# A change to a kernel

A Trainium2 kernel in raw Bass. Each change is traced through the code before it is run; then its result is given, and at the end why.

## The inputs

From the reference program:

~~~python
kernel_name = 'mk_flamingo_gated_d2_seqx_r2_f53e9f'
~~~

The reference program's inputs, by name, type and shape:

~~~text
x: float32 [8, 512, 512]
ctx_1024: float32 [8, 120, 512]
mask_BxS2_ik0: int32 [8, 120]
g_xattn: float32 [2]
g_ffn: float32 [2]
L0_xattn_W_q: float32 [512, 512]
L0_xattn_W_k: float32 [512, 512]
L0_xattn_W_v: float32 [512, 512]
L0_xattn_W_o: float32 [512, 512]
L0_ffn_Wc: float32 [512, 32, 4]
L0_ffn_bc: float32 [32, 4]
L0_ffn_W1: float32 [32, 4, 512, 32]
L0_ffn_b1: float32 [32, 4, 32]
L0_ffn_W2: float32 [32, 4, 512, 32]
L0_ffn_b2: float32 [32, 4, 512]
L1_xattn_Wq: float32 [512, 512]
L1_xattn_bq: float32 [512]
L1_xattn_Wk: float32 [512, 512]
L1_xattn_bk: float32 [512]
L1_xattn_Wv: float32 [512, 512]
L1_xattn_bv: float32 [512]
L1_xattn_Wo: float32 [512, 512]
L1_xattn_bo: float32 [512]
L1_ffn_W_r: float32 [512, 512]
L1_ffn_W_k: float32 [512, 512]
L1_ffn_W_v: float32 [512, 512]
L1_ffn_mu_r: float32 [512]
L1_ffn_mu_k: float32 [512]
~~~

## The kernel

This version passes the check below. Parts that the changes do not touch are left out, as marked.

~~~python
from collections import namedtuple
from contextlib import ExitStack
import concourse.bass as bass
import numpy as np
from concourse import mybir
ALU = mybir.AluOpType
ACT = mybir.ActivationFunctionType
AX = mybir.AxisListType
F32 = mybir.dt.float32
F32R = mybir.dt.float32r
I32 = mybir.dt.int32
P = 128
B, T, D = 8, 512, 512
S2 = 120
H, DK = 16, 32
C = D // P
NT = T // P
HJ = P // DK
ES, EF, G = 128, 32, 32
NG = B * T // G
GB = T // G
GT = P // G
NTILE = B * NT
# ... lines 24 to 30 left out
def f(ap):
    return ap.bitcast(F32)
EARLY_BYTES = 56800
KB = 1024
X_SPAN = 24 * KB + 32
# ... lines 36 to 45 left out
FFN_ROOMS = [("a1_wqh", (0, 16 * KB), "f_wh0 f_wl0"), ("a1_pr", (0, 16 * KB), "f_wh1 f_wl1"),
# ... lines 47 to 51 left out
             ("a1_pvs", (0, 4 * KB), "f_tmp"), ("e_b1", (0, 400), "f_mu f_gate f_stats f_mv f_mark f_ve f_rstd")]
HALF = B // 2
# ... lines 54 to 61 stand in the diff
Prepared = namedtuple("Prepared", "load_x load_weight load_constants high_parts low_parts tanh_gate power first_token "
                                  "mixes_low transposed mixes_high norm_first mixes_first transposes banks_back")
class Place:
    def __init__(self, nc, start, end):
        self.nc, self.here, self.end, self.at = nc, start, end, {}
    def __call__(self, name, shape, dt=F32):
        at = -(-self.here // 32) * 32
        self.here = at + 4 * int(np.prod(shape[1:]))
        assert self.here <= self.end, (name, self.here - self.end)
        self.at[name] = at
        return self.nc.alloc_sbuf_tensor_at(name, shape, dt, offset=at)
    def over(self, name, shape, other, dt=F32):
        return self.nc.alloc_sbuf_tensor_at(name, shape, dt, offset=self.at[other])
class Steps:
    def __init__(self, eng, sem, base=0):
        self.eng, self.sem, self.base, self.n = eng, sem, base, 0
# ... lines 78 to 80 left out
    def link(self, ins):
        self.count(ins)
        self.eng.wait_ge(self.sem, self.base + self.n)
# ... lines 84 to 97 left out
def three_passes(pe, out, lhs, rhs, ready=None):
    for c in range(C):
# ... lines 100 to 102 left out
        pe.matmul(out, ah, bh, start=(c == 0), stop=False)
# ... lines 104 to 110 stand in the diff
    w_hl = [(sb(f"kv_wh{i}", [P, C, D], F32R), sb(f"kv_wl{i}", [P, C, D], F32R)) for i in range(3)]
# ... lines 112 to 117 left out
    kh, kl = sb("kv_kh", [P, NK, HALF], F32R), sb("kv_kl", [P, NK, HALF], F32R)
    vo, bvm = sb("kv_vo", [S2, NV, D + 1]), sb("kv_bvm", [S2, 2, D])
    bk, bv = sb("kv_bk", [P, C]), sb("kv_bv", [S2, D])
# ... lines 121 to 128 stand in the diff
    w_in = [sem(f"kv_w_in{i}") for i in range(4)]
    hi_done, lo_done = sem("kv_hi_done"), sem("kv_lo_done")
    k_hi, k_lo, v_done = sem("kv_k_hi"), sem("kv_k_lo"), sem("kv_v_done")
# ... lines 132 to 139 stand in the diff
        units += [(1, "k", u), (1, "v", u - 2)]
    units += [(1, "v", 6), (1, "v", 7)]
    assert sorted(units) == [(lay, kind, u) for lay in range(2) for kind in "kv" for u in range(8)]
# ... lines 143 to 151 stand in the diff
    def stand_in(kind, u):
        return u - 1 if kind == "k" and u else 7 if kind == "v" and u == 5 else None
    def sync(sp):
        def load_w(i):
# ... lines 156 to 164 stand in the diff
            sp.wait_ge(k_lo, n + 1)
            sp.dma_start(kh_d[lay][rows, cols], f(kh[:, n % NK, :])).then_inc(k_st[n % NK], 16)
            sp.dma_start(kl_d[lay][rows, cols], f(kl[:, n % NK, :])).then_inc(k_st[n % NK], 16)
# ... lines 168 to 183 left out
        for n, (lay, kind, u) in enumerate(units):
# ... lines 185 to 190 left out
            elif not lay:
# ... lines 192 to 203 stand in the diff
            if n == 18:
# ... lines 205 to 211 stand in the diff
                following.load_output_weight(sp)
        for i in range(NK):
# ... lines 214 to 221 stand in the diff
        steps.link(pool.memset(vo[:, :, D:D + 1], 1.0))
# ... lines 223 to 232 stand in the diff
                pool.wait_ge(held_done, 1)
# ... lines 234 to 237 left out
                pool.tensor_tensor(kept[:, k], kraw[:, k], held[:, half * HALF:(half + 1) * HALF],
                                   ALU.mult).then_inc(kept_done, 1)
            j = norm_after(n)
# ... lines 241 to 246 stand in the diff
            for c in range(C):
                act.activation(wh[SLOT[i]][:, c], raw[SLOT[i]][:, c], ACT.Copy).then_inc(hi_done, 1)
# ... lines 249 to 257 left out
        for n, (lay, kind, u) in enumerate(units):
# ... lines 259 to 267 left out
            elif kind == "k":
                act.wait_ge(bias_in, 32)
                act.wait_ge(full[n % NB], n // NB + 1)
                if u >= NK:
# ... lines 272 to 294 stand in the diff
        def low_parts(hi, lo, whole, before):
            for c in range(C):
                dve.wait_ge(hi_done, before + c + 1)
                dve.tensor_tensor(lo[:, c], whole[:, c], f(hi[:, c]), ALU.subtract).then_inc(lo_done, 1)
# ... lines 299 to 323 left out
        def norm(j):
# ... lines 325 to 331 left out
            for t in range(NT):
                ins = dve.bn_aggr(mv[:, t, :], stats[:, t, :])
# ... lines 334 to 340 stand in the diff
        for n, (lay, kind, u) in enumerate(units):
# ... lines 342 to 347 left out
            if kind == "k" and not lay:
                dve.wait_ge(k_hi, u + 1)
                if u >= NK:
# ... lines 351 to 379 stand in the diff
            if n:
# ... lines 381 to 394 left out
            else:
                cols = slice(u * S2, (u + 1) * S2)
                last = three_passes(pe, bank[n % NB][0:S2, :],
# ... lines 398 to 405 stand in the diff
    return Engines(sync, gpsimd, scalar, vector, tensor), banks_read
# ... lines 407 to 409 left out
        self.before = {name: at for place in before for name, at in place.at.items()}
# ... lines 411 to 414 left out
        for of, (skip, size), names in self.rooms:
# ... lines 416 to 420 left out
    def over(self, name, shape, other, dt=F32):
        return self.nc.alloc_sbuf_tensor_at(name, shape, dt, offset=self.at[other])
class Uses:
    def __init__(self, before, turn, last, after=(), first=None):
        self.before, self.turn, self.last, self.after = before, turn, last, after
        self.first = turn if first is None else first
    def n(self, i, kind, k):
        known = i is None or isinstance(i, int)
        names = {None: self.before, 0: self.first, B - 1: self.last, B: self.after}.get(i, self.turn) \
            if known else self.turn
        at = [x for x, name in enumerate(names) if name == kind][k]
        if i is None:
            return at
        at += len(self.before)
        if known and i == 0:
            return at
        if known and i == B:
            return at + len(self.first) + len(self.turn) * (B - 2) + len(self.last)
        return i * len(self.turn) + (at + len(self.first) - len(self.turn))
def attention(nc, lay, io, early, late, sem, eight, after, front=None):
    route, merge = lay == 0, lay == 1
# ... lines 442 to 451 stand in the diff
        V = Uses(["ln1"] + ["q"] * 2, ["pv"] * C + ["q"] * 2 + ["o"] * 2, ["pv"] * C + ["o"] * 2)
        W = Uses(["merge"] * 2 + ["ln1"] + ["q"] * 2, ["merge"] * 2 + ["q"] * 2 + ["o"] * 2, ["o"] * 2)
        TB = Uses(["merge"] * 2 + ["ln1"] + ["max"] * 8 + ["mt"], ["merge"] * 2 + ["mt"], [])
    M = Uses([] if route else ["ln1"] + ["max"] * 8, ["sum"], ["sum"])
    XS = 3 if merge else 2
    TQ = T // 4
    WV = (("w", W), ("v", V))
    TW = (("t", TB), ("w", W))
    MT = (("m", M), ("t", TB))
    FOUR = (*TW, ("v", V), ("m", M))
    n_ = lambda s: f"a{lay}_{s}"
    shapes = dict(
        wqh=([P, C, D], F32R), wql=([P, C, D], F32R), woh=([P, C, D], F32R), wol=([P, C, D], F32R),
        kl=([P, C, S2], F32R), mpick=([P, C, S2], F32R), kbd=([P, C, HJ * S2], F32R), vals=([S2, D + 1], F32),
        pick=([S2, C, C, DK], F32), bc=([P, C, C, P], F32R), mx=([P, NT, HJ, DK], F32), ident=([P, P], F32),
        mhalf=([P, NT], F32), gate=([P, 2], F32), part=([P, 1], F32), stats=([P, NT, 6], F32), mv=([P, NT, 2], F32),
# ... lines 468 to 474 stand in the diff
    small = "ident mhalf gate part stats mv mark ve rstd"
    tile = {}
    def allot(place, these):
        for n in these.split():
# ... lines 479 to 486 stand in the diff
    wqh, wql, woh, wol, kl, mpick, kbd, v, pick, bc, mx, ident, mhalf, gate, part, stats, mv, mark, ve, rstd, qh, ql, \
        xth, xtl, pr, ath, atl, pvs, mt, rs, rx, xn, xs = (tile[n] for n in (
# ... lines 489 to 491 left out
    if merge:
# ... lines 493 to 507 stand in the diff
    full, free = {k: sem(n_("full_" + k)) for k in names}, {k: sem(n_("free_" + k)) for k in names}
    x_in, x_st = sem(n_("x_in")), sem(n_("x_st"))
    k_in, kbd_in, v_in = sem(n_("k_in")), sem(n_("kbd_in")), sem(n_("v_in"))
# ... lines 511 to 513 left out
    const = sem(n_("const"))
    e_hi, e_lo, gated = sem(n_("e_hi")), sem(n_("e_lo")), sem(n_("gated"))
    ve_done, rstd_done = sem(n_("ve_done")), sem(n_("rstd_done"))
    xt_hi, q_hi, a_hi, a_lo = (sem(n_(s)) for s in ("xt_hi", "q_hi", "a_hi", "a_lo"))
# ... lines 518 to 524 stand in the diff
        bo_gated, bo_added, sums_done = sem(n_("bo_gated")), sem(n_("bo_added")), sem(n_("sums_done"))
        rp_in, permb_in = [sem(n_(f"rp_in{t}")) for t in range(NT)], sem(n_("permb_in"))
# ... lines 527 to 532 stand in the diff
        with eng.Fori(begin, B - last) as i:
            turn(i)
        for i in range(B - last, B):
            turn(i)
    rows = lambda w: w.rearrange("(c p) n -> p c n", p=P)
# ... lines 538 to 545 stand in the diff
# ... lines 546 to 552 left out
        of = 0 if isinstance(j, int) and j < HALF else 1
        src = io["rp"][of].rearrange("u (c j a t) s d -> (u c) s j t a d", c=2, a=GT, t=NT)
# ... lines 555 to 565 left out
    def load_weights(sp):
        load_query_weight(sp)
        sp.dma_start(raw_c[:, :, :], rows(io["wc"])).then_inc(w_in[2], 16)
        load_gates(sp)
        sp.dma_start(bcol[:, :], io["bc"].rearrange("(p a) -> p a", a=1)).then_inc(c_in, 16)
# ... lines 571 to 577 stand in the diff
        steps = Steps(pool, fchain, CONST_STEPS[n][0] if n in CONST_STEPS else 0)
# ... lines 579 to 620 left out
        steps = Steps(pool, fchain, CONST_STEPS[0][1] - 1)
# ... lines 622 to 650 left out
    def output_weights_high(act):
        act.wait_ge(w_in[1], 16)
        for c in range(C):
            act.activation(woh[:, c], raw_o[:, c], ACT.Copy).then_inc(w_hi[1], 1)
    def low_parts(eng, i):
        hi, lo, raw = ((wqh, wql, raw_q), (woh, wol, raw_o))[i]
# ... lines 657 to 693 stand in the diff
# ... lines 694 to 719 left out
    def stored(eng):
        eng.wait_ge(xn_st, 16 * B)
        eng.wait_ge(x_st, 16 * B)
        eng.wait_ge(perm_st, 16 * B)
# ... lines 724 to 732 stand in the diff
            load_output_weight(sp)
        def store_normed(i):
            sp.dma_start(tokens(io["xn_out"][i - 1]), xn[:, :, :]).then_inc(xn_st, 16)
# ... lines 736 to 741 left out
        def turn(i):
# ... lines 743 to 750 left out
            if merge and last:
# ... lines 752 to 760 left out
                sp.wait_ge(full["s3"], S.n(i, "bc", 0) + 1)
                after[0].load_weight(sp, 2)
            if tail:
# ... lines 764 to 772 stand in the diff
# ... lines 773 to 805 left out
        if route:
# ... lines 807 to 814 left out
            sp.wait_ge(perm_st, 16 * B)
        sp.wait_ge(x_st, 16 * B)
    def gpsimd(pool):
# ... lines 818 to 823 stand in the diff
            pool.tensor_tensor(rstd[:, :], ve[:, :], mhalf[:, :], ALU.pow).then_inc(rstd_done, 1)
# ... lines 825 to 841 left out
        def turn(i):
# ... lines 843 to 856 left out
# ... lines 857 to 862 stand in the diff
                after[0].mixes_low(pool, 0, 1)
# ... lines 864 to 874 stand in the diff
                act.activation(xth[:, c], bank[k][:, :], ACT.Copy).then_inc(xt_hi, 1)
# ... lines 876 to 896 left out
        if route:
            act.wait_ge(c_in, 16 * 4)
# ... lines 899 to 904 stand in the diff
# ... lines 905 to 911 left out
            def values(g):
                act.wait_ge(full["v"], V.n(i, "pv", g) + 1)
# ... lines 914 to 926 stand in the diff
# ... lines 927 to 939 left out
# ... lines 940 to 946 stand in the diff
# ... lines 947 to 960 left out
            if tail:
# ... lines 962 to 967 stand in the diff
# ... lines 968 to 970 left out
        def behind(act, p):
            if p == 20:
                act.wait_ge(front.cleared, 1)
            if p == 22:
                act.wait_ge(w_in[2], 16)
                act.activation(b2h[:, :], b2[:, :], ACT.Copy).then_inc(e_hi, 1)
                act.wait_ge(c_in, 16 * 3)
                act.activation(gate[:, :], gate[:, :], ACT.Tanh).then_inc(gated, 1)
# ... lines 979 to 992 stand in the diff
# ... lines 993 to 1002 left out
    def vector(dve, step_of=None):
        steps = Steps(dve, dchain)
# ... lines 1005 to 1023 left out
        def merged(steps, i, j, t):
# ... lines 1025 to 1029 left out
            dve.scalar_tensor_tensor(out=xt, in0=bank[k][:, :], scalar=gate[:, 1:2], in1=xt,
# ... lines 1031 to 1037 stand in the diff
                dve.tensor_tensor(xtl[:, c], bank[k][:, :], f(xth[:, c]), ALU.subtract)\
                   .then_inc(free[k], 1)
# ... lines 1040 to 1073 left out
        def behind(dve, p):
# ... lines 1075 to 1085 left out
            if p == MERGE_AT:
# ... lines 1087 to 1089 left out
                variance(steps, 0, ins)
# ... lines 1091 to 1097 stand in the diff
                maxima(None, MAXIMA_AT.index(p))
# ... lines 1099 to 1120 left out
        def turn(i):
            last, tail = last_turn(i), route and not first_turn(i)
# ... lines 1123 to 1134 stand in the diff
                for t in range(NT):
                    ins = merged(steps, i, j, t)
                variance(steps, j, ins)
                if first_turn(i):
# ... lines 1139 to 1145 stand in the diff
                after[0].norm_first(dve)
# ... lines 1147 to 1189 left out
        if route:
# ... lines 1191 to 1195 left out
                after[0].evict_dve(dve, 0, s, [a for a in range(4) if not after[0].on_act(s, a)])
# ... lines 1197 to 1210 stand in the diff
                last.then_inc(full[k], 1)
        def second_norm(i, cs):
            pe.wait_ge(normed, NT * i)
            for c in cs:
                k, uses = TW[c % 2]
                pe.wait_ge(free[k], uses.n(i, "ln2", c // 2))
                for t in range(NT):
                    last = pe.transpose(bank[k][:, t * P:(t + 1) * P], xn[:, t, c * P:(c + 1) * P],
                                        ident[:, :])
# ... lines 1220 to 1227 stand in the diff
        def queries(i, m):
# ... lines 1229 to 1335 left out
        def turn(i):
# ... lines 1337 to 1368 left out
                ins.then_inc(full[k], 1)
# ... lines 1370 to 1377 stand in the diff
                pe.wait_ge(free["t"], TB.n(B - 2, "mt", 0) + 1)
                pe.wait_ge(free["w"], W.n(B - 2, "o", 1) + 1)
                after[0].transposes(pe, None, (0, 1))
# ... lines 1381 to 1388 stand in the diff
# ... lines 1389 to 1460 left out
        for k, uses in WV:
            pe.wait_ge(free[k], uses.n(B - 1, "o", 1) + 1)
    if merge:
# ... lines 1464 to 1471 stand in the diff
# ... lines 1472 to 1480 left out
    chosen = sb["weights"]("e_chosen", [P, NTILE, ES])
# ... lines 1482 to 1489 left out
    x_in = [[sem(f"e_x_in{i}{q}") for q in range(4)] for i in range(2)]
# ... lines 1491 to 1517 left out
        sp.dma_start(chosen[:, tiles], io["chosen"][:, tiles]).then_inc(chosen_in[q], 16)
# ... lines 1519 to 1723 left out
    def turned(i, c):
        if i is None:
            return TURN_BANK[c % 2], c // 2
        return TURN_BANK[c], i + 2 if c < 2 else 3 * i + 1
# ... lines 1728 to 1732 left out
    mu, gate = tile("f_mu", [P, 2, C]), tile("f_gate", [P, 1])
    x4 = tile("f_x4", [P, 4, NT, D])
    xn = tile("f_xn", [P, NT, D])
    stats, mv = tile("f_stats", [P, NT, 6]), tile("f_mv", [P, NT, 2])
    mark = tile("f_mark", [P, 1])
    ve, rstd = tile("f_ve", [P, NT]), tile("f_rstd", [P, NT])
# ... lines 1739 to 1742 left out
    kh, kl = tile("f_kh", [P, C, T], F32R), tile("f_kl", [P, C, T], F32R)
    th, tmp = tile("f_th", [P, NT, D]), tile("f_tmp", [P, 2, D])
    bank = {k: eight[i] for k, i in BANK.items()}
    full, free = {k: sem(k + "_full") for k in BANK}, {k: sem(k + "_free") for k in BANK}
    w_in, c_in, x_in, x_st = [sem(f"f_w_in{i}") for i in range(3)], sem("f_c_in"), sem("f_x_in"), sem("f_x_st")
    w_hi, w_lo = [sem(f"f_w_hi{i}") for i in range(3)], [sem(f"f_w_lo{i}") for i in range(3)]
    const, gated = sem("f_const"), sem("f_gated")
    ve_done, rstd_done, xn_done = sem("f_ve_done"), sem("f_rstd_done"), sem("f_xn_done")
# ... lines 1751 to 1900 left out
        steps = Steps(dve, dchain, LN_STEPS + C)
# ... lines 1902 to 1962 left out
def build(nc, a, out):
    def dram(name, shape, dt=F32):
        return nc.dram_tensor(name, shape, dt).ap()
    N = B * S2
    kh_d = [dram(f"s_kh{i}", (D, N)) for i in range(2)]
# ... lines 1968 to 1978 stand in the diff
                  bq=a["bq"], bo=a["bo"], kh=kh_d[1], kl=kl_d[1], v=v_d[1], x_out=x3_d, perm=perm_d, rp=rp_d,
                  b2=a["b2"])
    third = dict(w=[a["wk"], a["wr"], a["wv"]], mu=[a["mu_k"], a["mu_r"]], gate=a["g_ffn"][1:2], x=x3_d, out=out)
    with ExitStack() as ctx:
        eight = [ctx.enter_context(nc.psum_tensor(f"b{i}", [P, 512], F32)) for i in range(8)]
        sem = Semaphores(nc)
        base, split, top = nc.sbuf_base, nc.sbuf_base + EARLY_BYTES, nc.sbuf_top
# ... lines 1986 to 1988 left out
        ex, begun, front = experts(nc, spaces, sem, eight, dict(
            chosen=chosen_d, xn=xn_d.rearrange("b (t p) d -> (b t) p d", p=P), w1=a["w1"], b1=a["b1"], w2=a["w2"],
            rp=rp_d), behind)
        mine = len(sem.held)
# ... lines 1993 to 1999 stand in the diff
        behind.append(prologue)
        last_tiles = Tiles(nc, [*spaces.values(), *tiles.places.values()], FFN_ROOMS)
        ffn, prepared = feed_forward(nc, last_tiles, sem, eight, ident, mhalf, third)
# ... lines 2003 to 2041 left out
def kernel(**inputs):
# ... lines 2043 to 2045 left out
    columns = lambda a: a.reshape(C, P).T
# ... lines 2047 to 2053 stand in the diff
        w1=by_use(g["L0_ffn_W1"]).transpose(1, 0, 2).reshape(D, ES * EF),
# ... lines 2055 to 2061 left out
        tie=np.linspace(0.0, 1e-6, G, dtype=np.float32),
# ... lines 2063 to 2071 left out
~~~

## The check

Each version is built for the chip and then run in the instruction-level simulator with its race detector on. The run must end, and the outputs must be finite and agree with the reference within bounds. A version can fail by a data race, a semaphore race, a deadlock, NaN or inf, wrong values, a read of memory that it has not written, or a refusal by the build. The simulator fills memory that was never written with NaN and refuses most reads of bytes that still belong to an earlier tile.

## Change 1, to the kernel above

~~~diff
--- before.py
+++ after.py
@@ -54,8 +54,8 @@
 Engines = namedtuple("Engines", "sync gpsimd scalar vector tensor")
 LN_STEPS = 4
 MERGE_AT, NORM_AT, QUERIES_AT, MAXIMA_AT, ROWS_AT = 39, 40, (42, 44, 47, 51), (45, 49, 53, 55), 57
-Ahead = namedtuple("Ahead", "load_weights load_first load_output_weight constants query_weights_high first_norm_high "
-                            "first_norm_low first_norm_turned")
+Ahead = namedtuple("Ahead", "load_weights load_first load_output_weight constants first_norm query_weights_high first_norm_high "
+                            "first_norm_low")
 Begun = namedtuple("Begun", "load_ahead gather evict_act evict_dve on_act chosen")
 Behind = namedtuple("Behind", "load act dve pe")
 Front = namedtuple("Front", "cleared half_written written groups_read spare_banks banks")
@@ -104,7 +104,7 @@
         pe.matmul(out, ah, bl, start=False, stop=False)
         last = pe.matmul(out, al, bh, start=False, stop=(c == C - 1))
     return last
-def keys_and_values(nc, sb, sem, bank, ctx_t, weights, biases, mask, mask_t, x, kh_d, kl_d, v_d, xn_d, following):
+def keys_and_values(nc, sb, sem, bank, ctx_t, weights, biases, mask, mask_t, x, kh_d, kl_d, v_d, norms_d, following):
     N = B * S2
     HALF = N // 2
     NB, NK, NV, NX = 4, 3, 4, 3
@@ -121,8 +121,7 @@
     mcol_i, vm = sb("kv_mcol_i", [S2, B], I32), sb("kv_vm", [S2, B])
     share, empty, mean = sb("kv_share", [P, B]), sb("kv_empty", [P, B]), sb("kv_mean", [P, 2, B // 2])
     stats, mv, mark = sb("kv_stats", [P, NT, 6]), sb("kv_mv", [P, NT, 2]), sb("kv_mark", [P, 1])
-    ve, less, mhalf = sb("kv_ve", [P, NT]), sb("kv_less", [P, NT]), sb("kv_mhalf", [P, NT])
-    rstd, shift = sb("kv_rstd", [P, 2, NT]), sb("kv_shift", [P, 2, NT])
+    ve, mhalf, norms = sb("kv_ve", [P, NT]), sb("kv_mhalf", [P, NT]), sb("kv_norms", [P, B, 2, NT])
     xb = sb("kv_xb", [P, NX, NT, D])
     full = [sem(f"kv_full{i}") for i in range(NB)]
     ctx_in, bias_in = [sem(f"kv_ctx_in{c}") for c in range(C)], sem("kv_bias_in")
@@ -132,8 +131,8 @@
     k_st, v_st = [sem(f"kv_k_st{i}") for i in range(NK)], [sem(f"kv_v_st{i}") for i in range(NV)]
     mask_in, held_done, vm_done = sem("kv_mask_in"), sem("kv_held_done"), sem("kv_vm_done")
     k_raw, kept_done, k_new, bvm_done = sem("kv_k_raw"), sem("kv_kept_done"), sem("kv_k_new"), sem("kv_bvm_done")
-    x_in, x_st = [sem(f"kv_x_in{i}") for i in range(NX)], [sem(f"kv_x_st{i}") for i in range(NX)]
-    const, ve_done, rstd_done, xn_done = (sem("kv_" + s) for s in ("const", "ve_done", "rstd_done", "xn_done"))
+    x_in, norm_st = [sem(f"kv_x_in{i}") for i in range(NX)], [sem(f"kv_norm_st{i}") for i in range(2)]
+    const, ve_done, rstd_done = (sem("kv_" + s) for s in ("const", "ve_done", "rstd_done"))
     chain, pchain = sem("kv_chain"), sem("kv_pchain")
     units = [(0, "k", u) for u in range(8)] + [(0, "v", u) for u in range(8)] + [(1, "k", 0), (1, "k", 1)]
     for u in range(2, 8):
@@ -143,9 +142,10 @@
     SLOT = (0, 1, 2, 0)
     SPLITS = {3: 1, 9: 2, 14: 3}
     MASKS, LAST_K = 12, len(units) - 4
+    NORMED, NORMED_HIGH, NORMED_LOW = {21: (0, 1), 23: (2, 3)}, {25: (0, 1), 27: (2, 3)}, {26: (0, 1), 28: (2, 3)}
     def norm_after(n):
         return n // 3 if n % 3 == 1 and n // 3 < B else None
-    def apply_after(n):
+    def stored_after(n):
         return n // 3 - 1 if n % 3 == 0 and 0 < n // 3 <= B else None
     def new_key(kind, u):
         return u - 2 if kind == "k" and u >= 2 else u + 1 if kind == "v" and u >= 5 and u <= 6 else None
@@ -156,9 +156,9 @@
             sp.dma_start(raw[SLOT[i]][:, :, :], weights[i].rearrange("(c p) n -> p c n", p=P)).then_inc(w_in[i], 16)
         def load_x(j):
             sp.dma_start(xb[:, j % NX], x[j].rearrange("(t p) d -> p t d", p=P)).then_inc(x_in[j % NX], 16)
-        def store_xn(j):
-            sp.wait_ge(xn_done, NT * (j + 1))
-            sp.dma_start(xn_d[j].rearrange("(t p) d -> p t d", p=P), xb[:, j % NX]).then_inc(x_st[j % NX], 16)
+        def store_norm(j):
+            sp.wait_ge(rstd_done, j + 1)
+            sp.dma_start(norms_d[j].rearrange("a (t p) -> p a t", p=P), norms[:, j]).then_inc(norm_st[j > 0], 16)
         def store_k(lay, u):
             n, m, half = 8 * lay + u, u // 2, u % 2
             rows, cols = slice(m * P, (m + 1) * P), slice(half * HALF, (half + 1) * HALF)
@@ -192,12 +192,12 @@
                 store_k(lay, u)
             if lay and new_key(kind, u) is not None:
                 store_k(lay, new_key(kind, u))
-            j = apply_after(n)
+            j = stored_after(n)
             if j is not None:
-                store_xn(j)
+                store_norm(j)
             elif n % 3 == 2 and NX <= n // 3 + 2 < B:
                 j = n // 3 + 2
-                sp.wait_ge(x_st[j % NX], 16 * (j // NX))
+                sp.wait_ge(ve_done, j - NX + 1)
                 load_x(j)
             if n == 13:
                 following.load_weights(sp)
@@ -205,7 +205,7 @@
                 for b in range(NK):
                     sp.wait_ge(k_st[b], 32 * len(range(b, 8, NK)))
                 sp.wait_ge(v_st[0], 16)
-                sp.wait_ge(x_st[0], 16)
+                sp.wait_ge(norm_st[0], 16)
                 following.load_first(sp)
             if n == LAST_K + 1:
                 sp.wait_ge(full[LAST_K % NB], LAST_K // NB + 1)
@@ -214,8 +214,7 @@
             sp.wait_ge(k_st[i], 32 * len(range(i, 16, NK)))
         for i in range(NV):
             sp.wait_ge(v_st[i], 16 * 16 // NV)
-        for i in range(NX):
-            sp.wait_ge(x_st[i], 16 * len(range(i, B, NX)))
+        sp.wait_ge(norm_st[1], 16 * (B - 1))
     def gpsimd(pool):
         steps = Steps(pool, pchain)
         pool.memset(mhalf[:, :], -0.5)
@@ -223,10 +222,7 @@
         pool.drain().then_inc(const, 1)
         def power(j):
             pool.wait_ge(ve_done, j + 1)
-            if j >= 2:
-                pool.wait_ge(xn_done, NT * (j - 1))
-            steps.link(pool.tensor_tensor(rstd[:, j % 2, :], ve[:, :], mhalf[:, :], ALU.pow))
-            pool.tensor_tensor(shift[:, j % 2, :], less[:, :], rstd[:, j % 2, :], ALU.mult).then_inc(rstd_done, 1)
+            pool.tensor_tensor(norms[:, j, 1, :], ve[:, :], mhalf[:, :], ALU.pow).then_inc(rstd_done, 1)
         for n, (lay, kind, u) in enumerate(units):
             if lay and kind == "k":
                 half, k = u % 2, u % NK
@@ -241,6 +237,8 @@
             if j is not None:
                 power(j)
             following.constants(pool, n)
+            if n in NORMED:
+                following.first_norm(pool, 0, NORMED[n])
     def scalar(act):
         def high_parts(i):
             act.wait_ge(w_in[i], 16)
@@ -272,23 +270,22 @@
                     act.wait_ge(kept_done, u - NK + 1)
                 act.activation(kraw[:, u % NK, :], bank[n % NB][:, 0:HALF], ACT.Identity,
                                bias=bk[:, u // 2:u // 2 + 1]).then_inc(k_raw, 1)
-            elif lay:
+            elif not lay:
+                k = u % NV
+                act.wait_ge(full[n % NB], n // NB + 1)
+                if u >= NV:
+                    act.wait_ge(v_st[k], 16 * (u // NV))
+                act.wait_ge(const, 1)
+                act.activation(vo[:, k, 0:D], bank[n % NB][0:S2, :], ACT.Copy).then_inc(v_done, 1)
+            else:
                 act.wait_ge(vm_done, 1)
                 if u >= 2:
                     act.wait_ge(v_done, 8 + u - 1)
                 act.activation(bvm[:, u % 2, :], bv[:, :], ACT.Copy, scale=vm[:, u:u + 1]).then_inc(bvm_done, 1)
             if lay and new_key(kind, u) is not None:
                 new_high(new_key(kind, u))
-            if n == len(units) - 1:
-                following.first_norm_high(act, 0)
-            j = apply_after(n)
-            if j is not None:
-                act.wait_ge(rstd_done, j + 1)
-                for t in range(NT):
-                    act.activation(xb[:, j % NX, t], xb[:, j % NX, t], ACT.Identity,
-                                   scale=rstd[:, j % 2, t:t + 1], bias=shift[:, j % 2, t:t + 1])\
-                       .then_inc(xn_done, 1)
-        following.first_norm_high(act, 1)
+            if n in NORMED_HIGH:
+                following.first_norm_high(act, 0, NORMED_HIGH[n])
     def vector(dve):
         steps = Steps(dve, chain)
         by_batch = lambda a: a.rearrange("p (b s) -> p b s", s=S2)
@@ -334,7 +331,7 @@
             steps.link(ins)
             if j:
                 dve.wait_ge(rstd_done, j)
-            dve.tensor_scalar(less[:, :], mv[:, :, 0], -1.0, None, ALU.mult)
+            dve.tensor_scalar(norms[:, j, 0, :], mv[:, :, 0], 1.0, None, ALU.mult)
             dve.tensor_scalar(ve[:, :], mv[:, :, 1], EPS, None, ALU.add).then_inc(ve_done, 1)
         low_parts(wh[0], wl[0], raw[0], 0)
         low_parts(ch, cl, craw, C)
@@ -351,29 +348,23 @@
                     dve.wait_ge(k_st[u % NK], 32 * (u // NK))
                 dve.tensor_tensor(kl[:, u % NK, :], src[:, 0:HALF], f(kh[:, u % NK, :]), ALU.subtract)\
                    .then_inc(k_lo, 1)
-            elif kind == "v":
-                k = (8 * lay + u) % NV
+            elif kind == "v" and lay:
+                k = (8 + u) % NV
                 dve.wait_ge(full[n % NB], n // NB + 1)
-                if lay or u >= NV:
-                    dve.wait_ge(v_st[k], 16 * ((8 * lay + u) // NV))
-                if lay:
-                    dve.wait_ge(bvm_done, u + 1)
-                    dve.tensor_scalar(vo[:, k, D:D + 1], vm[:, u:u + 1], 1.0, None, ALU.mult)
-                    dve.scalar_tensor_tensor(out=vo[:, k, 0:D], in0=src[0:S2, :], scalar=vm[:, u:u + 1],
-                                             in1=bvm[:, u % 2, :], op0=ALU.mult, op1=ALU.add).then_inc(v_done, 1)
-                else:
-                    dve.wait_ge(const, 1)
-                    dve.tensor_copy(vo[:, k, 0:D], src[0:S2, :]).then_inc(v_done, 1)
+                dve.wait_ge(v_st[k], 16 * ((8 + u) // NV))
+                dve.wait_ge(bvm_done, u + 1)
+                dve.tensor_scalar(vo[:, k, D:D + 1], vm[:, u:u + 1], 1.0, None, ALU.mult)
+                dve.scalar_tensor_tensor(out=vo[:, k, 0:D], in0=src[0:S2, :], scalar=vm[:, u:u + 1],
+                                         in1=bvm[:, u % 2, :], op0=ALU.mult, op1=ALU.add).then_inc(v_done, 1)
             if lay and new_key(kind, u) is not None:
                 new_low(new_key(kind, u))
             if lay and stand_in(kind, u) is not None:
                 stand_ins(stand_in(kind, u))
-            if n == len(units) - 1:
-                following.first_norm_low(dve, 0)
+            if n in NORMED_LOW:
+                following.first_norm_low(dve, 0, NORMED_LOW[n])
             j = norm_after(n)
             if j is not None:
                 norm(j)
-        following.first_norm_low(dve, 1)
     def tensor(pe):
         for n, (lay, kind, u) in enumerate(units):
             i = 2 * lay + (kind == "v")
@@ -398,8 +389,6 @@
                                     lambda c: (ch[:, c, cols], cl[:, c, cols]),
                                     lambda c: (wh[s][:, c, :], wl[s][:, c, :]))
             last.then_inc(full[n % NB], 1)
-            if n >= len(units) - 2:
-                following.first_norm_turned(pe, n - len(units) + 2)
     def banks_read(pe):
         pe.wait_ge(v_done, 16)
         pe.wait_ge(k_raw, 8)
@@ -442,10 +431,10 @@
     if route:
         S = Uses(["max"] * C + ["score"], ["score"] * 3 + ["bc"] + ["max"] * C + ["score"], ["score"] * 3 + ["bc"])
         V = Uses(["q"] * 2, ["pv"] * C + ["q"] * 2 + ["o"] * 2, ["pv"] * C + ["o"] * 2)
-        W = Uses(["ln1"] * 2 + ["q"] * 2, ["ln1"] * 2 + ["ln2"] * 2 + ["q"] * 2 + ["o"] * 2, ["ln2"] * 2 + ["o"] * 2,
-                 ["ln2"] * 2, ["ln1"] * 2 + ["q"] * 2 + ["o"] * 2)
-        TB = Uses(["ln1"] * 2 + ["mt"], ["ln1"] * 2 + ["ln2"] * 2 + ["logits", "chosen", "mt"],
-                  ["ln2"] * 2 + ["logits", "chosen"], ["ln2"] * 2 + ["logits", "chosen"], ["ln1"] * 2 + ["mt"])
+        W = Uses(["q"] * 2, ["ln2"] * 2 + ["q"] * 2 + ["o"] * 2, ["ln2"] * 2 + ["o"] * 2, ["ln2"] * 2,
+                 ["q"] * 2 + ["o"] * 2)
+        TB = Uses(["mt"], ["ln2"] * 2 + ["logits", "chosen", "mt"], ["ln2"] * 2 + ["logits", "chosen"],
+                  ["ln2"] * 2 + ["logits", "chosen"], ["mt"])
     else:
         S = Uses(["score"], ["score"] * 3 + ["ln1", "bc"] + ["max"] * C + ["score"],
                  ["score"] * 3 + ["bc"])
@@ -468,7 +457,7 @@
         mark=([P, NT + 1], F32), ve=([P, NT], F32), rstd=([P, NT], F32), qh=([P, C, T], F32R), ql=([P, C, T], F32R),
         xth=([P, C, T], F32R), xtl=([P, C, T], F32R), pr=([S2, RING, T], F32), ath=([P, C, T], F32R),
         atl=([P, C, T], F32R), pvs=([P, C, T], F32), mt=([P, T], F32R), rs=([P, TQ], F32), rx=([P, TQ], F32R),
-        xn=([P, NT, D], F32), x=([P, XS, NT, D] if route else [P, XS, X_SPAN // 4], F32), xn1=([P, NT, D], F32), wch=([P, C, ES], F32R),
+        xn=([P, NT, D], F32), x=([P, XS, NT, D] if route else [P, XS, X_SPAN // 4], F32), xr=([P, C, T], F32), mr=([P, 2, T], F32), wch=([P, C, ES], F32R),
         wcl=([P, C, ES], F32R), bcol=([P, 1], F32), tie=([P, G], F32), lg=([P, T], F32), gmax=([P, GB], F32),
         perm=([P, T], F32), chosen=([P, NT, ES], F32), bq=([P, C], F32), bo=([P, D], F32), b2h=([ES, D], F32R),
         b2l=([ES, D], F32R), rp=([ES, NT, GT, D], F32), permb=([ES, T], F32R), sums=([S2, C, C, DK], F32))
@@ -479,8 +468,8 @@
             shape, dt = shapes[n]
             tile[n] = place(n_(n), shape, dt)
     if route:
-        allot(early, "wqh wql kl mpick kbd vals pick bc mx xn1 wch wcl bcol tie " + small)
-        allot(late, "qh ql xth xtl woh wol pr ath atl pvs mt rs rx lg gmax perm chosen xn x")
+        allot(early, "wqh wql kl mpick kbd vals pick bc mx xr wch wcl bcol tie " + small)
+        allot(late, "qh ql xth xtl woh wol pr ath atl pvs mt rs rx lg gmax perm chosen xn x mr")
     else:
         allot(early, "wqh wql xth xtl rp xn permb b2h b2l bo x qh ql pvs woh wol pr ath atl kbd kl mpick vals pick bc mx "
                      "mt rs rx sums bq " + small)
@@ -493,15 +482,14 @@
         xs = xs[:, :, 0:NT * D].rearrange("p x (t d) -> p x t d", d=D)
     place_of = lambda j: j % XS if route else (j + 2) % XS
     if route:
-        xn1, wch, wcl, bcol, tie, lg, gmax, perm, chosen = (tile[n] for n in (
-            "xn1 wch wcl bcol tie lg gmax perm chosen").split())
+        xr, mr, wch, wcl, bcol, tie, lg, gmax, perm, chosen = (tile[n] for n in (
+            "xr mr wch wcl bcol tie lg gmax perm chosen").split())
         raw_c = early.over(n_("raw_c"), [P, C, ES], n_("wcl"))
         sums = pick
     else:
-        xn1 = xn
         bq, bo, b2h, b2l, rp, permb, sums = (tile[n] for n in "bq bo b2h b2l rp permb sums".split())
         b2 = early.over(n_("b2"), [ES, D], n_("b2l"))
-    blank = xn1[:, :, :] if route else late.over(n_("blank"), [P, C, C * P], n_("bc"))
+    blank = xr[:, :, :] if route else late.over(n_("blank"), [P, C, C * P], n_("bc"))
     xn_0 = None if route else late.over(n_("xn_0"), [P, NT, D], n_("ql"))
     names = ("s0", "s1", "s2", "s3", "v", "w", "t", "m")
     bank = dict(zip(names, eight))
@@ -518,7 +506,8 @@
     dchain, fchain = sem(n_("dchain")), sem(n_("fchain"))
     normed, step = sem(n_("normed")), sem(n_("step"))
     if route:
-        xn1_in, xn_st, perm_st, chosen_st = (sem(n_(s)) for s in ("xn1_in", "xn_st", "perm_st", "chosen_st"))
+        xr_in, xn_st, perm_st, chosen_st = (sem(n_(s)) for s in ("xr_in", "xn_st", "perm_st", "chosen_st"))
+        centred, scaled, xt_lo = sem(n_("centred")), sem(n_("scaled")), sem(n_("xt_lo"))
         permed, yt_hi = sem(n_("permed")), sem(n_("yt_hi"))
     else:
         bo_in = sem(n_("bo_in"))
@@ -527,6 +516,7 @@
     last_turn = lambda i: isinstance(i, int) and i == B - 1
     first_turn = lambda i: isinstance(i, int) and i == 0
     prior = lambda i: None if first_turn(i) else i - 1
+    two_ahead = lambda i: not isinstance(i, int) or i < B - 2
     def turns(eng, turn, last=1, begin=2 if route else 1):
         for i in range(begin):
             turn(i)
@@ -538,8 +528,10 @@
     tokens = lambda a: a.rearrange("(t p) d -> p t d", p=P)
     def load_x(sp, j):
         sp.dma_start(xs[:, place_of(j)], tokens(io["x"][j])).then_inc(x_in, 16)
-    def load_normed(sp, j):
-        sp.dma_start(xn1[:, :, :], tokens(io["xn_in"][j])).then_inc(xn1_in, 16)
+    def load_turned(sp, j):
+        sp.dma_start(xr[:, :, :], rows(io["x_t"][j])).then_inc(xr_in, 16)
+        sp.dma_start(mr[:, :, :].rearrange("p a t -> p (a t)"),
+                     io["norms"][j].rearrange("a t -> (a t)").partition_broadcast(P)).then_inc(xr_in, 16)
     def load_keys(sp, j):
         cols = bass.ds(j * S2, S2)
         src = io["kh"].rearrange("(c j p) s -> j p c s", p=DK, j=HJ)
@@ -571,7 +563,7 @@
         sp.dma_start(tie[:, :], io["tie"].partition_broadcast(P)).then_inc(c_in, 16)
     def load_first(sp):
         sp.wait_ge(const, 4)
-        load_normed(sp, 0)
+        load_turned(sp, 0)
         load_keys(sp, 0)
         load_v(sp, 0)
     def constants(pool, n):
@@ -657,37 +649,30 @@
         for c in range(C):
             eng.wait_ge(w_hi[i], c + 1)
             eng.tensor_tensor(lo[:, c], raw[:, c], f(hi[:, c]), ALU.subtract).then_inc(w_lo[i], 1)
-    def first_norm_turned(pe, i):
-        pe.wait_ge(const, 4)
-        pe.wait_ge(xn1_in, 16)
-        for c in (2 * i, 2 * i + 1):
-            k, uses = TW[c % 2]
-            pe.wait_ge(free[k], uses.n(None, "ln1", c // 2))
-            for t in range(NT):
-                last = pe.transpose(bank[k][:, t * P:(t + 1) * P], xn1[:, t, c * P:(c + 1) * P], ident[:, :])
-            last.then_inc(full[k], 1)
-    def first_norm_high(act, i):
-        for c in (2 * i, 2 * i + 1):
-            k, uses = TW[c % 2]
-            act.wait_ge(full[k], uses.n(None, "ln1", c // 2) + 1)
-            act.activation(xth[:, c], bank[k][:, :], ACT.Copy).then_inc(xt_hi, 1)
-    def first_norm_low(dve, i):
-        for c in (2 * i, 2 * i + 1):
-            k = TW[c % 2][0]
-            dve.wait_ge(xt_hi, c + 1)
-            dve.tensor_tensor(xtl[:, c], bank[k][:, :], f(xth[:, c]), ALU.subtract).then_inc(free[k], 1)
+    def first_norm(pool, j, cs):
+        for c in cs:
+            pool.wait_ge(xr_in, 32 * (j + 1))
+            pool.tensor_tensor(xr[:, c], xr[:, c], mr[:, 0], ALU.subtract).then_inc(centred, 1)
+        for c in cs:
+            pool.wait_ge(centred, C * j + c + 1)
+            pool.tensor_tensor(xr[:, c], xr[:, c], mr[:, 1], ALU.mult).then_inc(scaled, 1)
+    def first_norm_high(act, j, cs=range(C)):
+        for c in cs:
+            act.wait_ge(scaled, C * j + c + 1)
+            act.activation(xth[:, c], xr[:, c], ACT.Copy).then_inc(xt_hi, 1)
+    def first_norm_low(dve, j, cs=range(C)):
+        for c in cs:
+            dve.wait_ge(xt_hi, C * j + c + 1)
+            dve.tensor_tensor(xtl[:, c], xr[:, c], f(xth[:, c]), ALU.subtract).then_inc(xt_lo, 1)
     def max_bank(i, r, t):
         if merge and i is None:
             k, uses = MT[t % 2]
             return k, uses.n(None, "max", 2 * r + t // 2)
         return f"s{t}", S.n(i, "max", r)
     def turned(i, c):
-        if merge and i is not None:
+        if i is not None:
             return f"s{c}", S.n(i, "ln1", 0)
-        if merge:
-            return FOUR[c][0], FOUR[c][1].n(None, "ln1", 0)
-        k, uses = TW[c % 2]
-        return k, uses.n(i, "ln1", c // 2)
+        return FOUR[c][0], FOUR[c][1].n(None, "ln1", 0)
     def load_behind(sp, u):
         if u == 6:
             sp.wait_ge(front.cleared, 1)
@@ -724,9 +709,8 @@
     def sync(sp):
         if route:
             load_x(sp, 0)
-            for k, uses in TW:
-                sp.wait_ge(full[k], uses.n(None, "ln1", 1) + 1)
-            load_normed(sp, 1)
+            sp.wait_ge(xt_lo, C)
+            load_turned(sp, 1)
         else:
             for q in range(4):
                 front.written(sp, q)
@@ -764,9 +748,8 @@
                 sp.wait_ge(normed, NT * i)
                 store_normed(i)
             if route and ahead:
-                for k, uses in TW:
-                    sp.wait_ge(full[k], uses.n(i, "ln1", 1) + 1)
-                load_normed(sp, i + 2)
+                sp.wait_ge(xt_lo, C * (i + 2))
+                load_turned(sp, i + 2)
             if merge and ahead:
                 for k, uses in TW:
                     sp.wait_ge(full[k], uses.n(i, "merge", 1) + 1)
@@ -818,6 +801,7 @@
         if merge:
             constants(pool, 0)
         else:
+            first_norm(pool, 1, range(C))
             low_parts(pool, 1)
         def power(count):
             pool.wait_ge(ve_done, count + 1)
@@ -857,6 +841,8 @@
             for g in range(C):
                 pool.wait_ge(a_hi, C * i + g + 1)
                 pool.tensor_tensor(atl[:, g], pvs[:, g], f(ath[:, g]), ALU.subtract).then_inc(a_lo, 1)
+            if route and two_ahead(i):
+                first_norm(pool, i + 2, range(C))
             if merge and last:
                 after[0].low_parts(pool, 0)
                 after[0].low_parts(pool, 1)
@@ -864,11 +850,11 @@
             if merge and not last:
                 pool.wait_ge(full["m"], M.n(i, "sum", 0) + 1)
                 weigh_sums(i + 1)
-        turns(pool, turn)
+        turns(pool, turn, 2 if route else 1)
         if route:
             power(B - 1)
     def scalar(act, step_of=None):
-        def first_norm(i, cs):
+        def turned_high(i, cs):
             for c in cs:
                 k, use = turned(i, c)
                 act.wait_ge(full[k], use + 1)
@@ -899,6 +885,7 @@
             act.activation(gate[:, :], gate[:, :], ACT.Tanh).then_inc(gated, 1)
             queries(None, range(C))
             output_weights_high(act)
+            first_norm_high(act, 1)
             negated_max(None)
         def turn(i):
             last, tail = last_turn(i), route and not first_turn(i)
@@ -914,13 +901,9 @@
                 act.activation(pvs[:, g], bank["v"][:, :], ACT.Copy).then_inc(free["v"], 1)
             for h in range(0, 4):
                 exp(h)
-            if route and not last:
-                first_norm(i, (0, 1))
             for h in range(4, 8):
                 exp(h)
             values(0)
-            if route and not last:
-                first_norm(i, (2, 3))
             if merge and last:
                 after[0].transposed(act, None, (0, 1))
             for h in range(8, 12):
@@ -940,7 +923,7 @@
             if merge and first_turn(i):
                 output_weights_high(act)
             if merge and not last:
-                first_norm(i, range(C))
+                turned_high(i, range(C))
             if merge and last:
                 after[0].mixes_high(act, 0, 0, (2, 3))
             values(3)
@@ -962,6 +945,8 @@
                 choices_out(i)
             if not last:
                 queries(i, (3,))
+                if route and two_ahead(i):
+                    first_norm_high(act, i + 2)
                 negated_max(i)
             if merge and last:
                 after[0].tanh_gate(act)
@@ -979,14 +964,14 @@
             if p == MERGE_AT:
                 query_weights_high(act)
             if p == NORM_AT:
-                first_norm(None, range(C))
+                turned_high(None, range(C))
             if p in QUERIES_AT:
                 queries(None, (QUERIES_AT.index(p),))
             if p == ROWS_AT:
                 negated_max(None)
         if step_of is not None:
             return behind(act, step_of)
-        turns(act, turn)
+        turns(act, turn, 2 if route else 1)
         if route:
             every = range(4)
             after[0].evict_act(act, 0, 0, every)
@@ -1031,7 +1016,7 @@
                                      op0=ALU.mult, op1=ALU.add).then_inc(free[k], 1)
             dve.wait_ge(free[k], uses.n(i, "merge", t // 2) + 1)
             return statistics(steps, xs[:, place_of(j)], t)
-        def first_norm(i, j, cs):
+        def turned_low(i, j, cs):
             for c in cs:
                 k, _ = turned(i, c)
                 dve.wait_ge(xt_hi, C * j + c + 1)
@@ -1091,7 +1076,7 @@
                 apply(xs[:, place_of(0)], 0, xn_0)
                 low_parts(dve, 0)
             if p == NORM_AT:
-                first_norm(None, 0, range(C))
+                turned_low(None, 0, range(C))
             if p in QUERIES_AT:
                 queries(0, (QUERIES_AT.index(p),))
             if p in MAXIMA_AT:
@@ -1123,12 +1108,10 @@
             steps = Steps(dve, dchain, BEFORE if first_turn(i) else BEFORE + FIRST + TURN * (i - 1))
             j = i + 1
             if route:
-                if not last:
-                    first_norm(i, j, (0, 1))
                 if tail:
                     apply(xs[:, place_of(i - 1)], i - 1)
                 if not last:
-                    first_norm(i, j, (2, 3))
+                    first_norm_low(dve, j)
                 if tail:
                     second_norm(i, range(C))
             elif not last:
@@ -1139,7 +1122,7 @@
                     for q in (2, 3):
                         front.written(dve, q)
                 apply(xs[:, place_of(j)], j)
-                first_norm(i, j, range(C))
+                turned_low(i, j, range(C))
             else:
                 dve.wait_ge(x_st, 16 * (B - 1))
                 dve.wait_ge(bo_added, NT * B)
@@ -1197,14 +1180,11 @@
             stored(dve)
     def tensor(pe, banks_read=None, step_of=None):
         def first_norm(i, cs):
-            if merge:
-                pe.wait_ge(normed, NT * (1 if i is None else i + 2))
-            else:
-                pe.wait_ge(xn1_in, 16 * (1 if i is None else i + 2))
+            pe.wait_ge(normed, NT * (1 if i is None else i + 2))
             for c in cs:
                 k, use = turned(i, c)
                 pe.wait_ge(free[k], use)
-                src = xn_0 if merge and i is None else xn1
+                src = xn_0 if i is None else xn
                 for t in range(NT):
                     last = pe.transpose(bank[k][:, t * P:(t + 1) * P], src[:, t, c * P:(c + 1) * P],
                                         ident[:, :])
@@ -1220,8 +1200,11 @@
                 last.then_inc(full[k], 1)
         def first_ready(i):
             def ready(c):
-                k, use = turned(i, c)
-                pe.wait_ge(free[k], use + 1)
+                if route:
+                    pe.wait_ge(xt_lo, C * (0 if i is None else i + 1) + c + 1)
+                else:
+                    k, use = turned(i, c)
+                    pe.wait_ge(free[k], use + 1)
             return ready
         def second_ready(i):
             return lambda c: pe.wait_ge(free[TW[c % 2][0]], TW[c % 2][1].n(i, "ln2", c // 2) + 1)
@@ -1370,8 +1353,6 @@
             if merging:
                 merge_tile(i, i + 1, 0)
                 merge_tile(i, i + 1, 1)
-            elif route and not last_:
-                first_norm(i, (0, 1))
             scores(i, i, 1)
             values(0)
             if merge and last_:
@@ -1381,8 +1362,6 @@
             if merging:
                 merge_tile(i, i + 1, 2)
                 merge_tile(i, i + 1, 3)
-            elif route and not last_:
-                first_norm(i, (2, 3))
             scores(i, i, 2)
             values(1)
             if merge and last_:
@@ -1464,8 +1443,8 @@
         return Engines(sync, gpsimd, scalar, vector, tensor), banks_free, ident, mhalf, \
             Behind(load_behind, lambda act, k: scalar(act, k), lambda dve, k: vector(dve, k),
                    lambda pe, k: tensor(pe, None, k))
-    ahead = Ahead(load_weights, load_first, load_output_weight, constants, query_weights_high, first_norm_high,
-              first_norm_low, first_norm_turned)
+    ahead = Ahead(load_weights, load_first, load_output_weight, constants, first_norm, query_weights_high,
+                  first_norm_high, first_norm_low)
     return Engines(sync, gpsimd, scalar, vector, tensor), ahead
 def experts(nc, sb, sem, eight, io, behind):
     XQ = NTILE // 4
@@ -1968,11 +1947,11 @@
     kl_d = [dram(f"s_kl{i}", (D, N)) for i in range(2)]
     v_d = [dram(f"s_v{i}", (N, D + 1)) for i in range(2)]
     x1_d, x3_d, xn_d = dram("s_x1", (B, T, D)), dram("s_x3", (B, T, D)), dram("s_xn", (B, T, D))
-    xn0_d = dram("s_xn0", (B, T, D))
+    norms_d = dram("s_norms", (B, 2, T))
     perm_d = dram("s_perm", (ES, B * T))
     chosen_d = dram("s_chosen", (P, NTILE, ES))
     rp_d = [dram(f"s_rp{i}", (EK // 2, P, EJ, D)) for i in range(2)]
-    first = dict(x=a["x"], xn_in=xn0_d, wq=a["q0"], wo=a["o0"], gate=a["g_xattn"][0:1],
+    first = dict(x=a["x"], x_t=a["x_t"], norms=norms_d, wq=a["q0"], wo=a["o0"], gate=a["g_xattn"][0:1],
                  gate_before=a["g_ffn"][0:1], wc=a["wc"], bc=a["bc"], tie=a["tie"], kh=kh_d[0], kl=kl_d[0],
                  v=v_d[0], x_out=x1_d, xn_out=xn_d, perm=perm_d, chosen=chosen_d)
     second = dict(x=x1_d, wq=a["q1"], wo=a["o1"], gate=a["g_xattn"][1:2], gate_before=a["g_ffn"][0:1],
@@ -1993,7 +1972,7 @@
         l0, ahead = attention(nc, 0, first, Place(nc, base, split), Place(nc, split, top), sem, eight, [begun])
         kv, banks_read = keys_and_values(nc, Place(nc, split, top), sem, eight, a["ctx_t"],
                                          [a["k0"], a["v0"], a["k1"], a["v1"]], [a["bk"], a["bv"]], a["mask"],
-                                         a["mask_t"], a["x"], kh_d, kl_d, v_d, xn0_d, ahead)
+                                         a["mask_t"], a["x"], kh_d, kl_d, v_d, norms_d, ahead)
         numbers = sem.passed(mine, len(sem.held))
         tiles = Tiles(nc, spaces.values(), SECOND_ROOMS)
         l1, banks_free, ident, mhalf, prologue = attention(nc, 1, second, tiles, tiles, sem, eight, later, front)
@@ -2047,7 +2026,7 @@
     by_use = lambda a: a.reshape(EK // 2, 2, 2, 2, *a.shape[2:]).transpose(0, 2, 3, 1, *range(4, a.ndim + 2))\
         .reshape(ES, *a.shape[2:])
     arrays = dict(
-        x=g["x"], ctx_t=g["ctx_1024"].reshape(B * S2, D).T, mask=g["mask_BxS2_ik0"], mask_t=g["mask_BxS2_ik0"].T,
+        x=g["x"], x_t=g["x"].transpose(0, 2, 1), ctx_t=g["ctx_1024"].reshape(B * S2, D).T, mask=g["mask_BxS2_ik0"], mask_t=g["mask_BxS2_ik0"].T,
         g_xattn=g["g_xattn"], g_ffn=g["g_ffn"],
         q0=g["L0_xattn_W_q"].T, k0=g["L0_xattn_W_k"].T, v0=g["L0_xattn_W_v"].T, o0=g["L0_xattn_W_o"].T,
         wc=g["L0_ffn_Wc"].reshape(D, ES), bc=g["L0_ffn_bc"].reshape(ES),
~~~

### Trace

1. Hunks in diff order.
- `Ahead` gains `first_norm` and loses `first_norm_turned`; both sides have matching fields.
- kv tiles: `less`, `rstd` and `shift` go, and `norms` [P,8,2,4] comes. Semaphores: `x_st` becomes `norm_st` x2, and `xn_done` goes.
- `NORMED`, `NORMED_HIGH` and `NORMED_LOW` tables; `store_norm` replaces `store_xn`; the `load_x` guard becomes `ve_done`.
- Pool `power` writes `norms[:, j, 1]`; the layer 0 v copy moves from DVE to ACT; kv units now call the first norm pieces.
- `Uses` of W and TB lose "ln1" for route. `xn1` becomes `xr` (same 8192 bytes, early), and `mr` [P,2,T] goes last in late.
- Attention: `load_turned`, `first_norm`, `first_norm_high`, `first_norm_low`, `two_ahead`, `turns(..., 2)`; PE `first_ready` waits on `xt_lo`.
- DRAM: `norms_d`, `x_t`.

2. Units. There are 32: n=0..7 are k of layer 0, 8..15 v of layer 0, 16 and 17 k0 and k1 of layer 1, then k2,v0,...,k7 at 28, v5 at 29, v6, v7. `norm_after` gives j=0..7 at n=1..22 and `stored_after` gives j=0..7 at n=3..24. The final SP wait is `norm_st[1]` at 16*7, so all seven later stores land before `load_turned(sp, 1)`. Norm 0 has its own semaphore, waited at n=18. Closed.

3. Does `xb` get overwritten too early? x3 is loaded at n=5 behind `ve_done` 1, which the in-order DVE raises after norm 0 and its linked statistics. x7 is loaded at n=17 behind `ve_done` 5, so x4 has been read. Nothing else reads `xb` now. Closed for these tiles.

4. ACT v copy. ACT waits `full`, `v_st` and `const`, then raises `v_done` 1..8. DVE raises 9..16. Can DVE raise 9 before ACT raises 8? DVE needs `bvm_done` 1, which ACT raises after its eight copies. The ones column that DVE rewrites in layer 1 follows `v_st`, which follows a store that follows ACT's `const` wait. Closed.

5. Later turns. ACT writes `xth` for i+2 after `queries(i,(3,))`, whose `full` wait shows that PE finished reading the tokens of i+1. DVE writes `xtl` behind `xt_hi`. SP loads i+2 behind `xt_lo` 4*(i+2): 8 at i=0, 20 at i=3, 28 at i=5. Pool waits `xr_in` 32*(i+3). With last=2, Fori covers 2..5, and turns 6 and 7 skip the load-ahead. The circle pool i, ACT i, DVE i+1, SP i+1 moves forward. No deadlock there.

6. Early `xth` and `xtl`. Both Places start at `split`. Late offsets: qh 0, ql 8192, xth 16384, xtl 24576. The kv weights begin the same Place: wh0, wl0, wh1, wl1. So `xth` is `kv_wh1`, weight slot 1, last read by PE at n=15. ACT writes it at n=25 after waiting `full` of later units, and DVE likewise at n=26. Closed.

7. `mr` is a new write target during kv. At n=18 SP runs `load_first`, whose `load_turned(sp, 0)` writes `mr`, a late tile. Which kv bytes lie under it? Late before `mr`: six 8192 tiles = 49152; ath, atl, pvs = 24576; mt, rs, rx, lg, gmax, perm, chosen = 9280; xn and x = 24576; sum 107584, plus 2048*RING. `mr` then spans 4096 bytes.

8. RING's definition is left out, but layer 1 allocates the same shape. Its tiles: wq 16384, xt 16384, rp 32768, xn 8192, permb 2048, b2 4096, bo 2048, x data 24576, qh/ql/pvs 24576, wo 16384, ath/atl 16384 = 163840. kbd, kl, mpick, vals, pick, bc, mx, mt, rs, rx and sums add about 31000, and the small ones about 900. That is about 195.7 thousand bytes of the roughly 212992 usable per partition that the Trainium skill gives in its SBUF notes, which leaves room for RING at most 8 if the tiles are disjoint. `("a1_pr", (0, 16 * KB), ...)` also fits RING=8. So `mr` starts near 107584+16384 = 123968 and ends near 128064.

9. kv side, in allocation order: weights 49152; ch and cl, indexed over N=960 columns, 30720; `kraw` 5760; kh and kl 11520; vo about 8224; bvm 4096; bk and bv 2080. This sums to about 111550 before held, masks and statistics; `xb` (24576) follows last. Lines 112 to 117 are left out, so the total is a lower bound. With held (about 3840) and small tiles, `xb` starts near 116000 and slots 0 and 1 end near 132500. `mr` at 123968 lies in those slots. Extra hidden tiles would push vo, bvm or bv under it instead, all used to the end of kv.

10. Could that storage be idle at n=18? x7, slot 1, is loaded at n=17 and read by norm 7 at n=22. x6, slot 0, is read by norm 6 at n=19. Before the load SP has waited only `rstd_done` 6, from `store_norm(5)`; the `k_st`, `v_st[0]`, `norm_st[0]` and `const` waits do not cover norms 6 and 7. Only slot 2 (x5) would be safe, and it starts near 132400. The old load touched only early tiles, so this overlap is new. The Trainium skill's DMA notes say that only completion semaphores order DMAs, so the loads of x7 and `mr` are unordered as well.

11. Remaining. `CONST_STEPS` is left out, so whether constants finish before pool blocks at n=21 cannot be told. The early tiles sum to about 55.6 thousand, under 56800. The arithmetic (x minus mean, times rstd, on transposed x) matches the old norm.

12. Weighing: the waits and counts of the rewritten norm hold. The exposed access is the DMA into `mr` at n=18, which by the reconstructed layout lands on live kv storage with nothing ordering it. The layout depends on RING and hidden tiles, so a pass remains possible. The forecast is a data race.

Verdict before the run: it fails with a data race (chance of passing: 35 in 100).

### Result

The version was refused by the build.

~~~text
ValueError: Your last dimension for s_norms ap.ap=[[1, 128], [128, 8]] isn't contiguous! This results in O(n) DMAs for 1 element each. Fix or silence with `dma_start(..., allow_slow_non_contiguous=True)` or `with nc.allow_non_contiguous_dma(reason=...)`, which add [1, 1] padding
  line 1984, in build: @block.sync
  line 1986, in _: kv.sync(sp)
  line 197, in sync: store_norm(j)
  line 161, in store_norm: sp.dma_start(norms_d[j].rearrange("a (t p) -> p a t", p=P), norms[:, j]).then_inc(norm_st[j > 0], 16)
~~~

## Trying a fix

The build refuses the store in `store_norm` at `line 161`: the DRAM side, `norms_d[j].rearrange("a (t p) -> p a t", p=P)`, has the pattern `[[1, 128], [128, 8]]`. `norms_d` is (B, 2, T), so one partition's two groups of NT=4 values fold into 8 elements that lie 128 apart, one descriptor for each element. The change's new scratch layout and this store set it off. A repair can give each partition's 8 values contiguous storage without silencing the message. Transposing in the broadcast load would only move the slip to its source. So the scratch becomes (B, P, 2, NT), the store and the broadcast load both stay contiguous, `mr` keeps that order, and `first_norm` reads it through a strided view, which a compute engine may do.

~~~diff
--- before.py
+++ after.py
@@ -159,5 +159,5 @@
         def store_norm(j):
             sp.wait_ge(rstd_done, j + 1)
-            sp.dma_start(norms_d[j].rearrange("a (t p) -> p a t", p=P), norms[:, j]).then_inc(norm_st[j > 0], 16)
+            sp.dma_start(norms_d[j], norms[:, j]).then_inc(norm_st[j > 0], 16)
         def store_k(lay, u):
             n, m, half = 8 * lay + u, u // 2, u % 2
@@ -458,5 +458,5 @@
         xth=([P, C, T], F32R), xtl=([P, C, T], F32R), pr=([S2, RING, T], F32), ath=([P, C, T], F32R),
         atl=([P, C, T], F32R), pvs=([P, C, T], F32), mt=([P, T], F32R), rs=([P, TQ], F32), rx=([P, TQ], F32R),
-        xn=([P, NT, D], F32), x=([P, XS, NT, D] if route else [P, XS, X_SPAN // 4], F32), xr=([P, C, T], F32), mr=([P, 2, T], F32), wch=([P, C, ES], F32R),
+        xn=([P, NT, D], F32), x=([P, XS, NT, D] if route else [P, XS, X_SPAN // 4], F32), xr=([P, C, T], F32), mr=([P, P, 2, NT], F32), wch=([P, C, ES], F32R),
         wcl=([P, C, ES], F32R), bcol=([P, 1], F32), tie=([P, G], F32), lg=([P, T], F32), gmax=([P, GB], F32),
         perm=([P, T], F32), chosen=([P, NT, ES], F32), bq=([P, C], F32), bo=([P, D], F32), b2h=([ES, D], F32R),
@@ -531,6 +531,6 @@
     def load_turned(sp, j):
         sp.dma_start(xr[:, :, :], rows(io["x_t"][j])).then_inc(xr_in, 16)
-        sp.dma_start(mr[:, :, :].rearrange("p a t -> p (a t)"),
-                     io["norms"][j].rearrange("a t -> (a t)").partition_broadcast(P)).then_inc(xr_in, 16)
+        sp.dma_start(mr[:, :, :, :].rearrange("p q a t -> p (q a t)"),
+                     io["norms"][j].rearrange("q a t -> (q a t)").partition_broadcast(P)).then_inc(xr_in, 16)
     def load_keys(sp, j):
         cols = bass.ds(j * S2, S2)
@@ -651,10 +651,12 @@
             eng.tensor_tensor(lo[:, c], raw[:, c], f(hi[:, c]), ALU.subtract).then_inc(w_lo[i], 1)
     def first_norm(pool, j, cs):
+        by_tile = lambda c: xr[:, c].rearrange("p (t q) -> p t q", q=P)
+        of_tokens = lambda a: mr[:, :, a, :].rearrange("p q t -> p t q")
         for c in cs:
             pool.wait_ge(xr_in, 32 * (j + 1))
-            pool.tensor_tensor(xr[:, c], xr[:, c], mr[:, 0], ALU.subtract).then_inc(centred, 1)
+            pool.tensor_tensor(by_tile(c), by_tile(c), of_tokens(0), ALU.subtract).then_inc(centred, 1)
         for c in cs:
             pool.wait_ge(centred, C * j + c + 1)
-            pool.tensor_tensor(xr[:, c], xr[:, c], mr[:, 1], ALU.mult).then_inc(scaled, 1)
+            pool.tensor_tensor(by_tile(c), by_tile(c), of_tokens(1), ALU.mult).then_inc(scaled, 1)
     def first_norm_high(act, j, cs=range(C)):
         for c in cs:
@@ -1948,5 +1950,5 @@
     v_d = [dram(f"s_v{i}", (N, D + 1)) for i in range(2)]
     x1_d, x3_d, xn_d = dram("s_x1", (B, T, D)), dram("s_x3", (B, T, D)), dram("s_xn", (B, T, D))
-    norms_d = dram("s_norms", (B, 2, T))
+    norms_d = dram("s_norms", (B, P, 2, NT))
     perm_d = dram("s_perm", (ES, B * T))
     chosen_d = dram("s_chosen", (P, NTILE, ES))
~~~

Both DMAs of `norms_d` now run over contiguous elements: 8 per partition in the store, 1024 in the broadcast load. Token `t * P + q` meets `mr[:, q, a, t]`, so the values are unchanged, as are the 4096 bytes of `mr` and every count. The refusal should go. It hid the overlap of step 10: the load of `mr` at n=18 likely lands on live `xb` slots. That makes a data race more probable than a pass. Chance of passing: 30 in 100.

The patched version failed with a data race.

~~~text
RaceCondition: Single-core race (core 0)
WRITE(a0_mr_99) without proper synchronization with prior op READ(kv_bv_126) which is Activation instruction #41, but this WRITE is only synchronized with Activation instructions through #40. The current op is SDMA packets on HWDGE queue of SP (qSPDynamicHW) engines 0,1,2,3,4,5,6,7,8,9,10,11,12,13,14,15 (#59 on engine 0).
Prior Instruction I-2165 : ACT Activation wait:S[kv_vm_done]>=1 out=[dt.float32@kv_bvm_124_set:[[1024, 120], [1, 512]]] in=[dt.float32@kv_bv_126_set:[[512, 120], [1, 512]], 0, dt.float32@kv_vm_128_set:[[8, 120], [1, 1]], 0] func=ActivationFunctionType.Copy  update:S[kv_bvm_done]++1
[cut]
~~~

### A second try, on top of the first

The first fault is gone: the build now accepts the store, and a second fault that it hid shows. Trace steps 7 to 10 expected it, but the owner is `bv` rather than an `xb` slot. `load_first` at n=18 makes SP write `a0_mr`, a late tile, while ACT's `act.activation(bvm[:, u % 2, :], bv[:, :], ...)` still reads `kv_bv`. SP has seen Activation only through #40 and the reader is #41; such readers run to v7. No early wait can cover them. `mr` needs storage that is dead at n=18: slot 2 of `xb`, whose last batch is x5. `store_norm(5)`, just before `load_first`, waits for `rstd_done` 6, which follows its statistics. Pinning `xb` and `mr` both to the end of the shared room gives that, whatever the hidden tile sizes.

~~~diff
--- before.py
+++ after.py
@@ -123,4 +123,5 @@
     stats, mv, mark = sb("kv_stats", [P, NT, 6]), sb("kv_mv", [P, NT, 2]), sb("kv_mark", [P, 1])
     ve, mhalf, norms = sb("kv_ve", [P, NT]), sb("kv_mhalf", [P, NT]), sb("kv_norms", [P, B, 2, NT])
+    sb.here = max(sb.here, sb.end // 32 * 32 - 4 * NX * NT * D)
     xb = sb("kv_xb", [P, NX, NT, D])
     full = [sem(f"kv_full{i}") for i in range(NB)]
@@ -470,5 +471,7 @@
     if route:
         allot(early, "wqh wql kl mpick kbd vals pick bc mx xr wch wcl bcol tie " + small)
-        allot(late, "qh ql xth xtl woh wol pr ath atl pvs mt rs rx lg gmax perm chosen xn x mr")
+        allot(late, "qh ql xth xtl woh wol pr ath atl pvs mt rs rx lg gmax perm chosen xn x")
+        late.here = max(late.here, late.end // 32 * 32 - 4 * 2 * T)
+        allot(late, "mr")
     else:
         allot(early, "wqh wql xth xtl rp xn permb b2h b2l bo x qh ql pvs woh wol pr ath atl kbd kl mpick vals pick bc mx "
~~~

Slot 2 fills the last 8192 bytes and `mr` the last 4096 of them, so `mr` touches only x5, already read. `xb` moves up only into space the same Place already held, so its assertion still passes. No count changes. The new risk is at the other end: the experts' loads ahead may use the top of memory while layer 0 still reads `mr`. `CONST_STEPS` and the new ACT and DVE timing could hide another fault too. Chance of passing: 57 in 100.

The patched version passed the check.

The runs confirm both faults; the patched version was not run on a chip. It cures them: the store is contiguous, and `mr` lies on dead storage. It gives up the packing of `xb` and `mr`, and Pool's unit-step reads of `mr`. The instructions that read `xb` stand in left-out lines, so that slot 2 has no reader after norm 5 rests on those lines and on the run that passed.

## Why change 1 failed

The rule on the last dimension comes from the builder's message; the Trainium skill's DMA page gives the cost, a descriptor per element. Before the change `"(t p) d -> p t d"` kept `d` innermost.

The second rule: a DMA's write must be ordered after every earlier read and write of those bytes. Where the earlier access is another engine's compute instruction, as here, the issuer must have waited for it, directly or through a chain or a barrier. Before the change `load_first` wrote only early tiles, where no kv tile lies.

On a chip. The build refuses this version, so no program exists and nothing reaches a chip.

The trace in hindsight. No step visited the access pattern of `store_norm`. Step 1 listed the function, and step 2 checked only its semaphore and the count of later stores, taking the DMA operand as legal. Multiplying out the strides would have shown the refusal, which comes before any race can be seen.

The forecast of step 12 was thus wrong for this version but right about the fault behind the refusal: the first try's run showed the race on `mr`. Step 9 left out of its sum `kept` and other tiles, whose allocation is not printed, so "`xb` starts near 116000" was not supported, and the address near 132400 in step 10 falls with it. The run bears out the other branch of step 9, in which hidden tiles push `bv` under `mr`. The slot numbers of step 10 follow from `j % NX` and hold, and so does its finding that slot 2 is safe. The patched version rests on that finding: it fixes both `xb` and `mr` to the end of the room. It needs no new wait, because at n=18 `store_norm(5)` has already waited for `rstd_done` 6, which Pool raises only after `ve_done` 6.

To carry over. When a change adds a DMA with a rearranged DRAM side, write out each [step, count] pair and check that the last dimension has step 1. A transpose that puts the partition index innermost in DRAM leaves a strided last dimension, which this builder refuses by default. When the change also adds a tile that is written early, find which earlier tile owns its bytes and who reads it last; where hidden sizes leave that open, fix both tiles to a common end.
